# A change to a kernel

A Trainium2 kernel in raw Bass. Each change is traced through the code before it is run; then its result is given, and at the end why.

## The inputs

From the reference program:

~~~python
kernel_name = 'mk_adaln_d1_jaxref_r2_8c51b6'
~~~

The reference program's inputs, by name, type and shape:

~~~text
L0_attn_x: float32 [1, 8192, 512]
L0_attn_A: float32 [512, 16, 16]
L0_attn_Bm: float32 [512, 16]
L0_attn_Cm: float32 [512, 16]
L0_attn_Dm: float32 [512]
L0_attn_ln_w: float32 [512]
L0_attn_ln_b: float32 [512]
L0_attn_W_out: float32 [512, 512]
L0_attn_b_out: float32 [512]
L0_ffn_Win: float32 [512, 64]
L0_ffn_bin_: float32 [64]
L0_ffn_W1: float32 [64, 16]
L0_ffn_b1: float32 [64, 16]
L0_ffn_W2: float32 [64, 16]
L0_ffn_b2: float32 [64]
L0_ffn_Wout: float32 [64, 512]
L0_ffn_bout: float32 [512]
L0_c: float32 [1, 512]
L0_wmod: float32 [512, 3072]
~~~

## The kernel

This version passes the check below. Parts that the changes do not touch are left out, as marked.

~~~python
import numpy as np
import concourse.bass as bass
from concourse import mybir
from contextlib import ExitStack
P = 128
D = 512
T = 8192
NS = 16
L = P
NC = T // L
GC = P // NS
NG = D // GC
HALVES = 2
HG = NG // HALVES
HD = D // HALVES
OCT = HG // 8
LEVELS = 7
PW = L
H0 = L - NC
SCANS = 6
STEPS = LEVELS * OCT
SSTEPS = SCANS * OCT
HSTEPS = STEPS + SSTEPS
QB = D // P
M = 64
INNER = 16
EPS = 1e-5
TPS = 4
NT = NC // TPS
TPU = 2
NU = NC // TPU
UW = TPU * P
XS = 8
FP = 2
LAG = 4
RELU_RING = 4
XR = 14
XC = 6
CB = 8
NB = NC // CB
MOD_STEP = 8
LNB = 4
LNA = 8
BDR = 4
BW = 4 * NS
QD = range(0, P, BW)
def adaln_ssm_kernel(nc, x_in, A_in, Bm_in, Cm_in, Dm_in, lnw_in, lnb_in, Wo_in, bo_in,
                     Win_in, bin_in, W1_in, b1_in, W2_in, b2_in, Wout_in, bout_in, c_in, wmod_in, out):
    f32 = mybir.dt.float32
    bf16 = mybir.dt.bfloat16
    ALU = mybir.AluOpType
    ACT = mybir.ActivationFunctionType
    AX = mybir.AxisListType
    kscr = nc.dram_tensor("kernel_taps", [D, 2 * L], f32, kind="Internal").ap()
    x_t = x_in[0].rearrange("(c p) d -> p c d", p=P)
    out_t = out[0].rearrange("(c p) d -> p c d", p=P)
    ctx = ExitStack()
    with ctx:
        def sb(name, shape, dt=f32):
            return ctx.enter_context(nc.sbuf_tensor(name, shape, dt))
        def sem(name):
            return ctx.enter_context(nc.semaphore(name))
        XY = sb("XY", [P, NB, D // 2, CB, 2])
        def column(c):
            return XY[:, c // CB, :, c % CB, :]
        def rows_of(ap):
            return ap.rearrange("p (i a) -> p i a", a=2)
        def pair_of(i):
            return XY[:, :, i, :, :].rearrange("p b c a -> p b (c a)")
        def channel(d):
            return XY[:, :, d // 2, :, d % 2]
        def flat_block(b):
            return XY[:, b, :, :, :].rearrange("p i c a -> p (i c a)")
        A0 = sb("arenaA", [P, 8736])
        PV = A0[:, 0:HG * 144].rearrange("p (g w) -> p g w", w=144)
        WP = A0[:, 4608:4608 + HG * 129].rearrange("p (g w) -> p g w", w=129)
        C0 = sb("arenaC", [P, 8192])
        BDs = C0[:, 0:2048].rearrange("p (r g m) -> p r g m", r=BDR, g=8)
        BDTs = C0[:, 2048:4096].rearrange("p (r g m) -> p r g m", r=BDR, g=8)
        UR = C0[:, 4096:5120]
        ROWS = sb("ROWS", [P, 4, D])
        ident = sb("ident", [P, P])
        bcs = sb("bcs", [P, 256])
        mask8 = sb("mask8", [P, GC])
        par = sb("par", [P, 2])
        par4 = sb("par4", [P, 4])
        ST = sb("ST", [P, 3, NC])
        ccol = sb("ccol", [P, QB])
        DmT = sb("DmT", [P, QB])
        cbsb = sb("cbsb", [P, 2 * QB])
        lnwb = sb("lnwb", [P, 2 * QB])
        bs6 = sb("bs6", [P, 4, 6])
        half_neg = sb("half_neg", [P, 8])
        CA1, SA, GA, GB = (ROWS[:, i, :] for i in range(4))
        mean_x, rstd_x, nmr_x = (ST[:, i, :] for i in range(3))
        wm = [flat_block(4 + i // 2)[:, (i % 2) * 2048:(i % 2 + 1) * 2048].rearrange("p (k n) -> p k n", k=QB) for i in range(6)]
        crep = GB.rearrange("p (k m) -> p k m", k=4)
        bcn = bcs[:, 0:128]
        CST = bcs[:, 0:128]
        BCT = bcs[:, 128:256]
        CM = UR.rearrange("p (g c) -> p g c", c=4 * GC)
        Uring = C0[:, 5120:6144].rearrange("p (r w) -> p r w", r=2)
        ktz = C0[:, 6144:6656].rearrange("p (b w) -> p b w", b=2)
        BDH = UR.rearrange("p (r h c) -> p r h c", r=2, h=GC)
        Tring = C0[:, 5120:8192].rearrange("p (r h i) -> p r h i", r=3, h=GC)
        xst = [C0[:, 5120 + r * D:5120 + (r + 1) * D] for r in range(XC)]
        xst += [flat_block(NB - 1)[:, r * D:(r + 1) * D] for r in range(XR - XC)]
        def slot(c):
            return c % XR if c < NC - 2 else c - (NC - 2)
        def turn(c):
            return 16 * (c // XR + 1) if c < NC - 2 else 16 * ((NC - 3) // XR + 2)
        ktu = C0[:, 6656:6912].rearrange("p (b w) -> p b w", b=2)
        ktsa = C0[:, 6912:7168].rearrange("p (b w) -> p b w", b=2)
        kts = C0[:, 7168:7424]
        zT = A0[:, 0:2048].rearrange("p (r q t) -> p r q t", r=2, q=QB)
        x2T = A0[:, 2048:3072].rearrange("p (q t) -> p q t", q=QB)
        hatX = A0[:, 3072:4096].rearrange("p (t d) -> p t d", t=TPU)
        rr = A0[:, 4096:5120].rearrange("p (r t) -> p r t", r=RELU_RING)
        gS = GA.rearrange("p (r t) -> p r t", r=2)
        hatY = C0[:, 0:1024].rearrange("p (t d) -> p t d", t=TPU)
        xr = [C0[:, 1024 * i:1024 * (i + 1)].rearrange("p (t d) -> p t d", t=TPU) for i in (1, 4, 5, 6, 7)]
        xr += [A0[:, 1024 * i:1024 * (i + 1)].rearrange("p (t d) -> p t d", t=TPU) for i in range(5, 8)]
        WoN = C0[:, 0:2048].rearrange("p (o d) -> p o d", o=QB)
        WoT = C0[:, 2048:4096].rearrange("p (q d) -> p q d", q=QB)
        Grow = CA1
        tmp = SA
        b1row, b2row = C0[:, 0:512], C0[:, 512:1024]
        part = C0[:, 1024:1280].bitcast(bf16)
        WoutN = C0[:, 1280:1792]
        WoutS = GB
        WinS = sb("WinS", [P, QB, M])
# ... lines 132 to 136 left out
        SB = b1f[:, 128:192]
# ... lines 138 to 149 left out
        PS = ctx.enter_context(nc.psum_tensor("PS", [P, 8, 512], f32))
        def pv_ps(r):
            return PS[:, 2 * r:2 * r + 2, :].rearrange("p b (s w) -> p (b s) w", w=128)
        def w_ps(r):
            return PS[:, 4 + r, :].rearrange("p (g w) -> p g w", w=64)
        S = {}
        for name in ("consts", "ident_r", "ld_c", "ld_bc", "ld_A", "ld_small", "silu_r", "crep_r", "mod_mm", "mod_ev",
                     "bct_mm", "bct_ev", "par_r", "v0_r", "w0_r",
                     "bn_r", "rst_r", "xh_r", "dchain", "pchain", "em_r", "pick_r", "cst_mm", "cst_ev", "parca_r", "suf_r",
                     "ksa_r", "ktt_mm", "ktt_ev", "yb_mm", "yb_ev", "sv_r",
                     "bdp_r", "bdt_r", "lvl_mm", "lvl_ev", "scan_h", "cm_r", "kz_r", "k_mm", "w128_mm", "w128_ev", "kt_r", "k_saved",
                     "ut_mm", "ut_ev", "u_mm", "u_ev", "bdh_r", "o_mm", "t_mm", "y_ev", "bz_r",
                     "ld_wo", "wo_tr", "wo_ev", "ld_w", "prep_r", "prep_mm",
                     "ty_mm", "gelu_r", "o1_mm", "x2_r", "yst", "yr_r", "yh_r", "x2st", "x2rs", "xh2_r", "tx_mm", "xT_r",
# ... lines 164 to 167 left out
        t_ld = [sem(f"t_ld{r}") for r in range(3)]
        xc_ld = [sem(f"xc_ld{r}") for r in range(XS)]
        x_st = [sem(f"x_st{r}") for r in range(XS)]
        MOD_ORDER = [1, 0, 4, 3, 2, 5]
        H_A, H_B = range(INNER // 2), range(INNER // 2, INNER)
        def tiles_of(n):
            return range(NC * n // STEPS, NC * (n + 1) // STEPS)
        block = ctx.enter_context(nc.Block())
        @block.sync
        def _(sp):
            with nc.allow_non_contiguous_dma(reason="columns of a few hundred elements"):
                sp.dma_start(ccol[:, :], c_in[0].rearrange("(k p) -> p k", p=P)).then_inc(S["ld_c"], 16)
                sp.dma_start(bcn[0:64, :], Bm_in.rearrange("(g c) n -> g (c n)", c=GC)).then_inc(S["ld_bc"], 16)
                sp.dma_start(bcn[64:128, :], Cm_in.rearrange("(g c) n -> g (c n)", c=GC)).then_inc(S["ld_bc"], 16)
                wv = wmod_in.rearrange("(k p) n -> p k n", p=P)
            Av = A_in.rearrange("(g c) n m -> (c n) g m", c=GC)
            def load_A(half):
                sp.dma_start(PV[:, :, PW:PW + NS], Av[:, half * HG:(half + 1) * HG, :]).then_inc(S["ld_A"], 16)
            load_A(0)
            with nc.allow_non_contiguous_dma(reason="columns of a few hundred elements"):
                sp.dma_start(DmT[:, :], Dm_in.rearrange("(k p) -> p k", p=P)).then_inc(S["ld_small"], 16)
                sp.dma_start(lnwb[:, 0:QB], lnw_in.rearrange("(k p) -> p k", p=P)).then_inc(S["ld_small"], 16)
                sp.dma_start(lnwb[:, QB:], lnb_in.rearrange("(k p) -> p k", p=P)).then_inc(S["ld_small"], 16)
            def load_x(c):
                if c >= XR:
                    sp.wait_ge(S["xh_r"], (c - XR if c < NC - 2 else NC - 8 + slot(c)) + 1)
                sp.dma_start(xst[slot(c)], x_t[:, c, :]).then_inc(x_ld[slot(c)], 16)
            for c in range(NC):
                load_x(c)
                if c >= XR - 1 and (c - XR + 1) % 3 == 0 and (c - XR + 1) // 3 < 6:
# ... lines 198 to 200 left out
            def load_last_weights(g):
                with nc.allow_non_contiguous_dma(reason="columns of a few hundred elements"):
                    if g == 1:
                        sp.wait_ge(S["lvl_mm"], HALVES * HSTEPS)
                        sp.dma_start(WoN, Wo_in.rearrange("(o p) d -> p o d", p=P)).then_inc(S["ld_wo"], 16)
                    if g == 4:
                        sp.dma_start(WinS[:, :, :], Win_in.rearrange("(q p) m -> p q m", p=P)).then_inc(S["ld_w"], 16)
                    if g in (5, 6):
                        rows = slice(64 * (g - 5), 64 * (g - 4))
                        for dst, src in ((W1c, W1_in), (b1c, b1_in), (W2c, W2_in)):
                            sp.dma_start(dst[rows, :], src).then_inc(S["ld_w"], 16)
                    if g in (7, 8):
                        rows = slice(64 * (g - 7), 64 * (g - 6))
                        sp.dma_start(b2c[rows, :], b2_in.rearrange("(m a) -> m a", a=1)).then_inc(S["ld_w"], 16)
                        sp.dma_start(binc[rows, :], bin_in.rearrange("(m a) -> m a", a=1)).then_inc(S["ld_w"], 16)
                    if g == 11:
                        sp.wait_ge(S["wo_tr"], QB)
                        sp.dma_start(b1row, bo_in.partition_broadcast(P)).then_inc(S["ld_w"], 16)
                        sp.dma_start(b2row, bout_in.partition_broadcast(P)).then_inc(S["ld_w"], 16)
                    if g in (12, 13):
                        sp.dma_start(WoutN[64 * (g - 12):64 * (g - 11), :], Wout_in).then_inc(S["ld_w"], 16)
            for half in range(HALVES):
                if half:
                    sp.wait_ge(S["o_mm"], half * HG)
                    sp.wait_ge(S["bdh_r"], half * HG)
                    load_A(half)
                sp.wait_ge(S["kt_r"], 2 * (half + 1))
                sp.dma_start(kscr[half * HD:(half + 1) * HD, :].rearrange("(b p) w -> p b w", p=P), ktz).then_inc(S["k_saved"], 16)
                sp.wait_ge(S["k_saved"], 16 * (half + 1))
                sp.wait_ge(S["u_mm"], 8 * (half + 1))
                sp.wait_ge(S["yb_mm"], half + 1)
                for g in range(HG):
                    n = half * HG + g
                    if n >= 3:
                        sp.wait_ge(S["t_mm"], n - 2)
                    row = (half * HG + g) * GC
                    src = bass.AP(kscr.tensor, row * 2 * L, [[1, P], [2 * L, GC], [1, L]])
                    sp.dma_start(Tring[:, n % 3, :, :], src).then_inc(t_ld[n % 3], 16)
                    if half == HALVES - 1:
                        load_last_weights(g)
            sp.wait_ge(S["t_mm"], NG)
            sp.wait_ge(S["bdh_r"], NG)
            def load_unit(u):
                sp.dma_start(xr[u % XS], x_t[:, u * TPU:(u + 1) * TPU, :]).then_inc(xc_ld[u % XS], 16)
            for u in range(XS):
                if u == 0:
                    sp.wait_ge(S["prep_r"], 2)
                load_unit(u)
            for u in range(NU):
                b = u % XS
                sp.wait_ge(S["x3_r"], TPU * (u + 1))
                sp.dma_start(out_t[:, u * TPU:(u + 1) * TPU, :], xr[b]).then_inc(x_st[b], 16)
                if u + XS < NU:
                    sp.wait_ge(x_st[b], 16 * (u // XS + 1))
                    load_unit(u + XS)
            for b in range(XS):
                sp.wait_ge(x_st[b], 16 * ((NU - 1 - b) // XS + 1))
        @block.gpsimd
        def _(gp):
            nch = [0]
            def chain(ins):
                nch[0] += 1
                ins.then_inc(S["pchain"], 1)
                gp.wait_ge(S["pchain"], nch[0])
# ... lines 265 to 268 left out
            gp.memset(ones_bf[:, :], 1.0).then_inc(S["consts"], 1)
            chain(gp.memset(mask8[:, :], 1.0))
            chain(gp.affine_select(out=mask8[:, :], in_=mask8[:, :], compare_op=ALU.is_ge, fill=0.0, base=0,
                                   pattern=[[-NS, GC]], channel_multiplier=1))
            gp.affine_select(out=mask8[:, :], in_=mask8[:, :], compare_op=ALU.is_ge, fill=0.0, base=NS - 1,
                             pattern=[[NS, GC]], channel_multiplier=-1).then_inc(S["consts"], 1)
            gp.wait_ge(S["consts"], 3)
            def rstd_of(var, mean, rstd, nmr, w, done):
                chain(gp.tensor_scalar(rstd, var, EPS, 0.0, ALU.add, ALU.add))
                chain(gp.tensor_tensor(rstd, rstd, half_neg[:, 0:w], ALU.pow))
                chain(gp.tensor_tensor(nmr, mean, rstd, ALU.mult))
                gp.tensor_scalar(nmr, nmr, -1.0, 0.0, ALU.mult, ALU.add).then_inc(done, 1)
            def power_blocks(half, n):
                step = half * HSTEPS + n
# ... lines 283 to 286 left out
                if step >= BDR:
                    gp.wait_ge(S["lvl_mm"], step - BDR + 1)
                    gp.wait_ge(S["bdt_r"], step - BDR + 1)
                src = PV[:, 8 * (n % OCT):8 * (n % OCT) + 8, PW:PW + NS].unsqueeze(2).to_broadcast([P, 8, 4, NS])
                msk = par4[:, :].unsqueeze(1).unsqueeze(3).to_broadcast([P, 8, 4, NS])
                gp.tensor_tensor(BDs[:, step % BDR, :, :].rearrange("p g (a m) -> p g a m", m=NS), src, msk,
                                 ALU.mult).then_inc(S["bdp_r"], 1)
            gp.wait_ge(S["par_r"], 6)
            for half in range(HALVES):
                base = half * HSTEPS
                for n in range(STEPS):
                    power_blocks(half, n)
                    if half == 0:
                        for c in tiles_of(n):
                            c1 = 0 if c == 0 else c + 2
                            if c1 % LNB == 0 and c1 < NC:
                                gp.wait_ge(S["bn_r"], c1 + LNB)
                                cc = slice(c1, c1 + LNB)
                                rstd_of(rstd_x[:, cc], mean_x[:, cc], rstd_x[:, cc], nmr_x[:, cc], LNB, S["rst_r"])
                    if half == 0 and n == STEPS - 4:
                        gp.wait_ge(S["cst_mm"], 1)
                        chain(gp.memset(suffix, 1.0))
                        gp.affine_select(out=suffix, in_=suffix, compare_op=ALU.is_ge, fill=0.0, base=0,
                                         pattern=[[-1, P]], channel_multiplier=1).then_inc(S["suf_r"], 1)
                    if n == STEPS - 2:
                        if half == 0:
                            gp.wait_ge(S["bct_ev"], 1)
                        else:
                            gp.wait_ge(S["o_mm"], half * HG)
                        chain(gp.memset(CM, 0.0))
                        for m in range(4):
                            cb = BCT[:, 64 + half * HG + m:64 + (half + 1) * HG:4].unsqueeze(2).to_broadcast([P, HG // 4, GC])
                            gp.tensor_tensor(CM[:, m::4, GC * m:GC * m + GC], cb,
                                             mask8[:, :].unsqueeze(1).to_broadcast([P, HG // 4, GC]), ALU.mult).then_inc(S["cm_r"], 1)
                if half == 0:
                    gp.wait_ge(S["xh_r"], NC)
                else:
                    gp.wait_ge(S["t_mm"], half * HG)
                gp.memset(ktz, 0.0).then_inc(S["kz_r"], 1)
                for i in range(OCT):
                    power_blocks(half, STEPS + i)
                gp.wait_ge(S["k_mm"], half + 1)
                gp.memset(BDH[:, :, :, 0:1], 0.0).then_inc(S["bz_r"], 1)
                for i in range(OCT, SSTEPS):
                    power_blocks(half, STEPS + i)
                for g in range(HG):
                    n = half * HG + g
                    if g % 8 == 0:
                        gp.wait_ge(S["scan_h"], half * SSTEPS + SSTEPS - OCT + g // 8 + 1)
                    if g >= 2:
                        gp.wait_ge(S["o_mm"], n - 1)
                    gp.tensor_tensor(BDH[:, g % 2, :, 1:NC], PV[:, g, H0:H0 + NC - 1].unsqueeze(1).to_broadcast([P, GC, NC - 1]),
                                     mask8[:, :].unsqueeze(2).to_broadcast([P, GC, NC - 1]), ALU.mult).then_inc(S["bdh_r"], 1)
            def rstd_y(v):
                gp.wait_ge(S["yst"], v + 1)
                if v >= 2:
                    gp.wait_ge(S["yh_r"], TPS * (v - 1))
                rstd_of(mvy[:, :, 1], mvy[:, :, 0], sy[:, v % 2, 0, :], sy[:, v % 2, 1, :], TPS, S["yr_r"])
            def residual(u):
                gp.wait_ge(xc_ld[u % XS], 16 * (u // XS + 1))
                for t in range(TPU):
                    c = TPU * u + t
                    chain(gp.tensor_scalar(tmp, xr[u % XS][:, t, :], rstd_x[:, c:c + 1], nmr_x[:, c:c + 1], ALU.mult, ALU.add))
                    chain(gp.tensor_tensor(tmp, tmp, Grow, ALU.mult))
                    gp.tensor_tensor(xr[u % XS][:, t, :], xr[u % XS][:, t, :], tmp, ALU.add).then_inc(S["xres_r"], 1)
                    gp.wait_ge(S["xres_r"], c + 1)
            gp.wait_ge(S["prep_r"], 2)
            rstd_y(0)
            residual(0)
            rstd_y(1)
            residual(1)
            for u in range(NU):
                gp.wait_ge(S["x2st"], u + 1)
                if u >= 2:
# ... lines 361 to 364 left out
                    rstd_y(u // 2 + 2)
                if u + 2 < NU:
                    residual(u + 2)
        @block.scalar
        def _(act):
            act.wait_ge(S["ld_c"], 16)
            act.activation(ccol[:, :], ccol[:, :], ACT.Silu).then_inc(S["silu_r"], 1)
            act.wait_ge(S["bct_mm"], 1)
            act.activation(BCT, PS[:, 7, 0:128], ACT.Copy).then_inc(S["bct_ev"], 1)
            act.wait_ge(S["bct_ev"], 1)
            def normalise_x(c):
                act.wait_ge(S["rst_r"], c // LNB + 1)
                if c % CB == 0 and 4 <= c // CB < 7:
                    act.wait_ge(S["mod_mm"], 2 * (c // CB - 3))
                if c == NC - CB:
                    act.wait_ge(S["xh_r"], NC - CB)
                act.activation(column(c), rows_of(xst[slot(c)]), ACT.Identity, scale=rstd_x[:, c:c + 1],
                               bias=nmr_x[:, c:c + 1]).then_inc(S["xh_r"], 1)
            for half in range(HALVES):
                base = half * HSTEPS
                if half:
                    act.wait_ge(S["o_mm"], half * HG)
                    act.wait_ge(S["bdh_r"], half * HG)
                act.activation(PV[:, :, PW - 1], BCT[:, half * HG:(half + 1) * HG], ACT.Copy).then_inc(S["v0_r"], 1)
                act.activation(WP[:, :, L], BCT[:, 64 + half * HG:64 + (half + 1) * HG], ACT.Copy).then_inc(S["v0_r"], 1)
                for c in tiles_of(0) if half == 0 else ():
                    normalise_x(c)
                for n in range(STEPS):
                    if half == 0 and n + 1 < STEPS:
                        for c in tiles_of(n + 1):
                            normalise_x(c)
                    k, o, r, w = n // OCT, n % OCT, (base + n) % 2, 2 ** (n // OCT)
                    if half == 0 and n == STEPS - 4:
                        act.wait_ge(S["cst_mm"], 1)
                        act.activation(CST, PS[:, 6, 0:128], ACT.Copy).then_inc(S["cst_ev"], 1)
                    act.wait_ge(S["lvl_mm"], base + n + 1)
                    act.activation(PV[:, 8 * o:8 * o + 8, PW:PW + NS], pv_ps(r)[:, :, w:w + NS], ACT.Copy)
                    act.activation(PV[:, 8 * o:8 * o + 8, PW - 2 * w:PW - w], pv_ps(r)[:, :, 0:w], ACT.Copy)
                    act.activation(WP[:, 8 * o:8 * o + 8, L + 1 - 2 * w:L + 1 - w], w_ps(r)[:, :, 0:w], ACT.Copy).then_inc(S["lvl_ev"], 1)
                act.wait_ge(S["w128_mm"], half + 1)
                act.activation(WP[:, :, 0], PS[:, 5, 0:HG], ACT.Copy).then_inc(S["w128_ev"], 1)
                for q in range(8):
                    n = 8 * half + q
# ... lines 408 to 413 left out
                    if q == 5:
                        act.wait_ge(S["ktt_mm"], half + 1)
                        act.activation(kts, PS[:, 4, HD:2 * HD], ACT.Copy).then_inc(S["ktt_ev"], 1)
                act.wait_ge(S["yb_mm"], half + 1)
                act.wait_ge(S["sv_r"], half + 1)
                act.activation(PV[:, :, 0:GC], PS[:, 5, HD:2 * HD].rearrange("p (g h) -> p g h", h=GC), ACT.Copy).then_inc(S["yb_ev"], 1)
                for i in range(SSTEPS):
                    k, o, n = i // OCT, i % OCT, base + STEPS + i
                    r = n % 2
                    act.wait_ge(S["lvl_mm"], n + 1)
                    act.activation(PV[:, 8 * o:8 * o + 8, PW:PW + NS], pv_ps(r)[:, :, NC:NC + NS], ACT.Copy).then_inc(S["lvl_ev"], 1)
            def yhat(u):
                v = u * TPU // TPS
                act.wait_ge(S["yr_r"], v + 1)
                if u >= 1:
                    act.wait_ge(S["ty_mm"], 2 * u)
                for t in range(TPU):
                    i = (u * TPU + t) % TPS
                    act.activation(rows_of(hatY[:, t, :]), column(u * TPU + t), ACT.Identity, scale=sy[:, v % 2, 0, i:i + 1],
                                   bias=sy[:, v % 2, 1, i:i + 1]).then_inc(S["yh_r"], 1)
            def gelu(u):
                if u >= 2:
                    act.wait_ge(S["o1_mm"], TPU * (u - 1))
                for q in range(QB):
                    act.wait_ge(S["ty_mm"], 2 * u + q // 2 + 1)
                    act.activation(zT[:, u % 2, q, :].rearrange("p (t i) -> p t i", i=P),
                                   PS[:, q // 2, (q % 2) * UW:(q % 2 + 1) * UW].rearrange("p (t i) -> p t i", i=P)[:, :, ::-1],
                                   ACT.Gelu, scale=lnwb[:, q:q + 1], bias=lnwb[:, QB + q:QB + q + 1]).then_inc(S["gelu_r"], 1)
            def xhat2(u):
                act.wait_ge(S["x2rs"], u + 1)
                if u >= 1:
                    act.wait_ge(S["tx_mm"], 2 * u)
                for t in range(TPU):
                    act.activation(hatX[:, t, :], xr[u % XS][:, t, :], ACT.Identity, scale=s2[:, u % 2, 0, t:t + 1],
                                   bias=s2[:, u % 2, 1, t:t + 1]).then_inc(S["xh2_r"], 1)
            def x2_columns(u, bs):
                if u >= 1:
                    act.wait_ge(S["s_mm"], u)
                for b in bs:
                    act.wait_ge(S["tx_mm"], 2 * u + b + 1)
                    act.activation(x2T[:, 2 * b:2 * b + 2, :].rearrange("p q t -> p (q t)"), PS[:, 4, :],
                                   ACT.Copy).then_inc(S["xT_r"], 1)
            def relus(p, hs):
                act.wait_ge(S["s_mm"], FP * (p + 1))
                for h in hs:
                    n = INNER * p + h
                    if n >= RELU_RING:
                        act.wait_ge(S["ffn_r"], n - RELU_RING + 1)
                    act.activation(rr[:, h % RELU_RING, :], PS[:, 5, 0:FP * P], ACT.Relu, scale=W1c[:, h:h + 1],
                                   bias=b1c[:, h:h + 1]).then_inc(S["relu_r"], 1)
# ... lines 464 to 486 left out
        def _(dve):
            nch = [0]
            def chain(ins):
                nch[0] += 1
                ins.then_inc(S["dchain"], 1)
                dve.wait_ge(S["dchain"], nch[0])
            dve.wait_ge(S["silu_r"], 1)
            dve.tensor_copy(crep, ccol[:, :].unsqueeze(2).to_broadcast([P, QB, P])).then_inc(S["crep_r"], 1)
            dve.wait_ge(S["consts"], 3)
            for e in range(2):
                dve.reduce_sum(par[:, e:e + 1], mask8[:, e::2], AX.X).then_inc(S["par_r"], 1)
            for e in range(4):
                dve.reduce_sum(par4[:, e:e + 1], mask8[:, e::4], AX.X).then_inc(S["par_r"], 1)
            dve.wait_ge(S["par_r"], 6)
            dve.reduce_sum(em[:, 0:GC], ident[:, :].rearrange("p (j c) -> p c j", c=GC), AX.X).then_inc(S["em_r"], 1)
            dve.reduce_sum(em[:, GC:], ident[:, :].rearrange("p (j c) -> p j c", c=GC), AX.X).then_inc(S["em_r"], 1)
            dve.wait_ge(S["em_r"], 2)
            dve.tensor_copy(spread.rearrange("p (c n) -> p c n", n=NS), em[:, 0:GC].unsqueeze(2).to_broadcast([P, GC, NS])).then_inc(S["pick_r"], 1)
            def mod_rows(which):
                for i in which:
# ... lines 507 to 535 left out
            def stats_x(c):
                dve.wait_ge(x_ld[slot(c)], turn(c))
                if c >= 4:
                    dve.wait_ge(S["bn_r"], c - 3)
                chain(dve.bn_stats(bs6[:, c % 4, :], xst[slot(c)]))
                dve.bn_aggr(ST[:, 0:2, c], bs6[:, c % 4, :]).then_inc(S["bn_r"], 1)
            def power_mats(half, n):
                step = half * HSTEPS + n
                if step >= BDR:
                    dve.wait_ge(S["lvl_mm"], step - BDR + 1)
                dve.wait_ge(S["bdp_r"], step + 1)
                dve.transpose(BDTs[:, step % BDR, :, :], BDs[:, step % BDR, :, :]).then_inc(S["bdt_r"], 1)
            def y_out(n, g):
                dve.wait_ge(S["t_mm"], n + 1)
                if g == 0:
                    dve.wait_ge(S["yb_ev"], n // HG + 1)
                i = n * GC // 2
                for a in range(2):
                    dst = XY[:, :, i:i + GC // 2, :, a].rearrange("p b i c -> p i b c")
                    src = PS[:, g % 4, :].rearrange("p (i a b c) -> p a i b c", a=2, b=NB, c=CB)[:, a, :, :, :]
                    row = PV[:, g, a:GC:2].unsqueeze(2).unsqueeze(3).to_broadcast([P, GC // 2, NB, CB])
                    ins = dve.tensor_tensor(dst, src, row, ALU.add)
                ins.then_inc(S["y_ev"], 1)
            def split_row(row, dst, k):
                up = PS[:, 7, :]
                if k < 2:
                    chain(dve.tensor_copy(part, row))
                    chain(dve.tensor_copy(up, part))
                    chain(dve.scalar_tensor_tensor(out=row, in0=up, scalar=em[:, k:k + 1], in1=row, op0=ALU.mult, op1=ALU.add))
                else:
                    chain(dve.tensor_scalar(dst, row, em[:, 2:3], None, ALU.mult))
# ... lines 567 to 596 left out
            for half in range(HALVES):
                base = half * HSTEPS
                for n in range(STEPS):
# ... lines 600 to 603 left out
                    if half == 0:
# ... lines 605 to 609 left out
                        if n == MOD_STEP + 12:
                            dve.tensor_tensor(picked.rearrange("p (s j) -> p s j", j=NS), casa[:, :].unsqueeze(2).to_broadcast([P, 2 * QB, NS]),
                                              em[:, GC:].unsqueeze(1).to_broadcast([P, 2 * QB, NS]), ALU.mult).then_inc(S["pick_r"], 1)
                for i in range(OCT):
                    power_mats(half, STEPS + i)
                if half == 0:
                    dve.wait_ge(S["cst_ev"], 1)
                    for a in range(2):
                        dve.tensor_scalar(parca[:, a, :], CST[:, 0:NG], par[:, a:a + 1], None, ALU.mult).then_inc(S["parca_r"], 1)
                dve.wait_ge(S["lvl_ev"], base + STEPS)
                sums = SB[:, half * HG:(half + 1) * HG]
                for o in range(OCT):
                    ins = dve.reduce_sum(sums[:, 8 * o:8 * o + 8], PV[:, 8 * o:8 * o + 8, 0:L], AX.X)
                chain(ins)
                dve.tensor_tensor(sums, sums, CST[:, NG + half * HG:NG + (half + 1) * HG], ALU.mult).then_inc(S["sv_r"], 1)
                dve.wait_ge(S["k_mm"], half + 1)
                dve.wait_ge(S["kz_r"], half + 1)
# ... lines 627 to 630 left out
                for b in range(2):
                    dve.tensor_scalar(ktz[:, b, 0:L], ktu[:, b, :], casa[:, 2 * half + b:2 * half + b + 1], None, ALU.mult).then_inc(S["kt_r"], 1)
                for b in range(2):
                    dve.tensor_scalar(ktsa[:, b, :], ktu[:, b, :], casa[:, QB + 2 * half + b:QB + 2 * half + b + 1], None,
                                      ALU.mult).then_inc(S["ksa_r"], 1)
                dve.wait_ge(S["parca_r"], 2)
                dve.wait_ge(S["sv_r"], half + 1)
# ... lines 638 to 660 left out
                for g in range(HG):
                    if half == HALVES - 1 and 7 <= g < 7 + QB:
                        q = g - 7
                        dve.wait_ge(S["wo_tr"], q + 1)
                        dve.tensor_tensor(WoT[:, q, :], PS[:, 6 + q % 2, :], GA, ALU.mult).then_inc(S["wo_ev"], 1)
                    y_out(half * HG + g, g)
                    if half == HALVES - 1:
# ... lines 668 to 715 left out
            def second_residual(u):
                for t in range(TPU):
                    n = TPU * u + t
                    x3 = xr[u % XS][:, t, :]
                    dve.wait_ge(S["o2_mm"], n + 1)
                    dve.wait_ge(S["xh2_r"], n + 1)
                    dve.tensor_tensor(x3, x3, PS[:, 6 + t, :], ALU.add).then_inc(S["x3_r"], 1)
            dve.wait_ge(S["y_ev"], NG)
            y_stats(0, range(TPS))
            y_stats(1, range(TPS))
# ... lines 726 to 740 left out
        def _(pe):
# ... lines 742 to 746 left out
            def mod_row(i):
                j = MOD_ORDER[i]
                pe.wait_ge(ld_wm[j], 16)
                if i:
                    pe.wait_ge(S["mod_ev"], i)
                for k in range(QB):
                    mm = pe.matmul(PS[:, 6 + i % 2, :], crep[:, k, :], wm[i][:, k, :], start=(k == 0), stop=(k == QB - 1))
                mm.then_inc(S["mod_mm"], 1)
            for half in range(HALVES):
                base = half * HSTEPS
                pe.wait_ge(S["v0_r"], 2 * (half + 1))
                if half:
                    pe.wait_ge(S["y_ev"], half * HG)
                for n in range(STEPS):
                    k, o, r, w = n // OCT, n % OCT, (base + n) % 2, 2 ** (n // OCT)
# ... lines 762 to 764 left out
                    if half == 0 and n == STEPS - 6:
                        pe.wait_ge(S["pick_r"], 2)
                        pe.matmul(PS[:, 6, 0:128], spread, picked, start=True, stop=True).then_inc(S["cst_mm"], 1)
                    pe.wait_ge(S["bdt_r"], base + n + 1)
                    if base + n >= 2:
                        pe.wait_ge(S["lvl_ev"], base + n - 1)
                    for j in range(8):
# ... lines 772 to 775 left out
                        for e in QD:
                            mm = pe.matmul(w_ps(r)[e:e + BW, j, 0:w], BDs[e:e + BW, b, j, :], WP[e:e + BW, g, L + 1 - w:L + 1],
                                           start=True, stop=True)
                    mm.then_inc(S["lvl_mm"], 1)
                pe.wait_ge(S["lvl_ev"], base + STEPS)
                pe.wait_ge(S["cm_r"], 4 * (half + 1))
                for b in range(2):
                    for m in range(4):
                        for e in range(4):
                            g = (4 * b + e) * 4 + m
                            mm = pe.matmul(PS[32 * e:32 * e + 32, 4, b * P:(b + 1) * P], CM[:, g, :], PV[:, g, 0:L],
                                           start=(m == 0), stop=(m == 3))
                mm.then_inc(S["k_mm"], 1)
                pe.wait_ge(S["bdt_r"], base + STEPS + OCT)
                for g in range(HG):
                    for e in QD:
                        mm = pe.matmul(PS[e:e + BW, 5, g:g + 1], BDs[e:e + BW, (base + STEPS + g // 8) % BDR, g % 8, :],
                                       WP[e:e + BW, g, L:L + 1], start=True, stop=True)
                mm.then_inc(S["w128_mm"], 1)
                def input_mats(q):
                    n = 8 * half + q
                    if q >= 2:
                        pe.wait_ge(S["ut_ev"], n - 1)
                    for i in range(4):
                        mm = pe.transpose(PS[:, 6 + q % 2, i * P:(i + 1) * P], PV[:, 4 * q + i, 0:L], ident[:, :])
                    mm.then_inc(S["ut_mm"], 1)
                if half == 0:
                    pe.wait_ge(S["cst_ev"], 1)
                    pe.wait_ge(S["xh_r"], NC)
                input_mats(0)
                for q in range(8):
# ... lines 807 to 812 left out
                    for i in range(4):
                        for e in range(4):
                            d = (half * HG + 4 * q + i) * GC + 2 * e
                            mm = pe.matmul(PS[32 * e:32 * e + 32, q % 4, i * P:(i + 1) * P],
                                           Uring[:, q % 2, i * P + 32 * e:i * P + 32 * e + 32], pair_of(d // 2),
                                           start=True, stop=True)
                    mm.then_inc(S["u_mm"], 1)
                    if q == 4:
                        pe.wait_ge(S["ksa_r"], 2 * (half + 1))
                        for b in range(2):
                            mm = pe.transpose(PS[:, 4, HD + b * P:HD + (b + 1) * P], ktsa[:, b, :], ident[:, :])
                        mm.then_inc(S["ktt_mm"], 1)
                pe.wait_ge(S["ktt_ev"], half + 1)
                pe.wait_ge(S["suf_r"], 1)
                pe.matmul(PS[:, 5, HD:2 * HD], suffix, kts, start=True, stop=True).then_inc(S["yb_mm"], 1)
                pe.wait_ge(S["u_ev"], 8 * half + 6)
                for i in range(SSTEPS):
# ... lines 830 to 835 left out
                    for j in range(8):
                        g = 8 * o + j
                        for e in QD:
                            mm = pe.matmul(pv_ps(n % 2)[e:e + BW, j, 0:NS + NC], BDTs[e:e + BW, n % BDR, j, :],
                                           PV[e:e + BW, g, H0:PW + NS], start=True, stop=True)
                    mm.then_inc(S["lvl_mm"], 1)
                pe.wait_ge(S["scan_h"], (half + 1) * SSTEPS)
                pe.wait_ge(S["w128_ev"], half + 1)
                for g in range(HG):
                    n = half * HG + g
                    if half == HALVES - 1 and 6 <= g < 6 + QB:
                        q = g - 6
                        pe.wait_ge(S["ld_wo"], 16)
                        if q >= 2:
                            pe.wait_ge(S["wo_ev"], q - 1)
                        for o in range(QB):
                            mm = pe.transpose(PS[:, 6 + q % 2, o * P:(o + 1) * P], WoN[:, o, q * P:(q + 1) * P], ident[:, :])
                        mm.then_inc(S["wo_tr"], 1)
                    if half == HALVES - 1 and g == 18:
                        pe.wait_ge(S["ld_w"], 16 * 15)
                        for r in range(2):
                            for q in range(QB):
                                mm = pe.matmul(PS[64 * r:64 * r + 64, 5, 0:1], WinS[:, q, :], cbsb[:, 4 + q:5 + q], start=(q == 0), stop=(q == QB - 1))
                        mm.then_inc(S["prep_mm"], 1)
                    if g >= 4:
                        pe.wait_ge(S["y_ev"], n - 3)
                    pe.wait_ge(S["bdh_r"], n + 1)
                    if g == 0:
                        pe.wait_ge(S["bz_r"], half + 1)
                    pe.matmul(PS[:, g % 4, :], WP[:, g, 0:L], BDH[:, g % 2, :, :], start=True, stop=False,
                              skip_group_check=True).then_inc(S["o_mm"], 1)
                    pe.wait_ge(t_ld[n % 3], 16 * (n // 3 + 1))
                    for h in range(GC):
                        for a in range(0, P, 64):
                            mm = pe.matmul(PS[a:a + 64, g % 4, h * NC:(h + 1) * NC], Tring[:, n % 3, h, a:a + 64], channel(n * GC + h),
                                           start=False, stop=(h == GC - 1), skip_group_check=True)
                    mm.then_inc(S["t_mm"], 1)
            pe.wait_ge(S["wo_ev"], QB)
            pe.wait_ge(S["y_ev"], NG)
            pe.wait_ge(S["prep_r"], 2)
            def t_y(u, b):
                pe.wait_ge(S["yh_r"], TPU * (u + 1))
                if u >= 1:
                    pe.wait_ge(S["gelu_r"], QB * (u - 1) + 2 * (b + 1))
                for q in (2 * b, 2 * b + 1):
                    for t in range(TPU):
                        i = (q % 2) * UW + t * P
                        mm = pe.transpose(PS[:, b, i:i + P], hatY[:, t, q * P:(q + 1) * P], ident[:, :])
                mm.then_inc(S["ty_mm"], 1)
            def out1(u, t, qs):
                n = TPU * u + t
                if qs[0] == 0:
                    pe.wait_ge(S["gelu_r"], QB * (u + 1))
                    if u >= 1:
                        pe.wait_ge(S["x2_r"], n - TPU + 1)
                for q in qs:
                    pe.matmul(PS[:, 2 + t, :], zT[:, u % 2, q, t * P:(t + 1) * P], WoT[:, q, :], start=(q == 0), stop=False)
                if qs[-1] == QB - 1:
                    pe.matmul(PS[:, 2 + t, :], ones_bf[0:3, :], bias1[0:3, :], start=False, stop=True).then_inc(S["o1_mm"], 1)
            def t_x(u, b):
                pe.wait_ge(S["xh2_r"], TPU * (u + 1))
                if 2 * u + b >= 1:
                    pe.wait_ge(S["xT_r"], 2 * u + b)
                for q in (2 * b, 2 * b + 1):
                    for t in range(TPU):
                        i = (q % 2) * UW + t * P
                        mm = pe.transpose(PS[:, 4, i:i + P], hatX[:, t, q * P:(q + 1) * P], ident[:, :])
                mm.then_inc(S["tx_mm"], 1)
            def s_prod(u):
                pe.wait_ge(S["xT_r"], 2 * (u + 1))
                if u >= FP:
                    pe.wait_ge(S["relu_r"], INNER * (u // FP))
                for q in range(QB):
                    for a in range(2):
                        x = x2T[:, q, :].rearrange("p (t a i) -> p a t i", a=2, i=M)[:, a, :, :]
                        mm = pe.matmul(PS[M * a:M * a + M, 5, (u % FP) * P:(u % FP + 1) * P], WinS[:, q, :], x,
                                       start=(q == 0), stop=(q == QB - 1))
                mm.then_inc(S["s_mm"], 1)
            def out2(u):
                pe.wait_ge(S["ffn_r"], INNER * (u // FP + 1))
                if u >= 1:
                    pe.wait_ge(S["x3_r"], TPU * u)
                for t in range(TPU):
                    i = (u % FP) * P + t * M
                    for a in range(2):
                        pe.matmul(PS[M * a:M * a + M, 6 + t, :], gS[M * a:M * a + M, (u // FP) % 2, i:i + M], WoutS[M * a:M * a + M, :],
                                  start=True, stop=False)
                for t in range(TPU):
                    pe.matmul(PS[:, 6 + t, :], ones_bf[0:3, :], bias2[0:3, :], start=False, stop=True).then_inc(S["o2_mm"], 1)
            t_y(0, 0)
            t_y(0, 1)
            for u in range(NU + LAG):
# ... lines 928 to 946 left out
                if u % 2 == 0 and 2 <= u <= NU:
                    s_prod(u - 1)
def scan_add(dve, S, PV, pv_ps, half, base, i, ALU):
    k, o, n = i // OCT, i % OCT, base + STEPS + i
    w = 2 ** k
    dve.wait_ge(S["lvl_ev"], n + 1)
    st = PV[:, 8 * o:8 * o + 8, H0 + w:H0 + NC]
    dve.tensor_tensor(st, st, pv_ps(n % 2)[:, :, 0:NC - w], ALU.add).then_inc(S["scan_h"], 1)
_INS = ['L0_attn_x', 'L0_attn_A', 'L0_attn_Bm', 'L0_attn_Cm', 'L0_attn_Dm', 'L0_attn_ln_w', 'L0_attn_ln_b',
        'L0_attn_W_out', 'L0_attn_b_out', 'L0_ffn_Win', 'L0_ffn_bin_', 'L0_ffn_W1', 'L0_ffn_b1', 'L0_ffn_W2',
        'L0_ffn_b2', 'L0_ffn_Wout', 'L0_ffn_bout', 'L0_c', 'L0_wmod']
def kernel(**inputs):
# ... lines 959 to 964 left out
    for name in _INS:
        a = _np.ascontiguousarray(inputs[name])
        arrays[f"in_{name}"] = a
        args.append(nc.dram_tensor(f"in_{name}", a.shape, _mybir.dt.from_np(a.dtype), kind="ExternalInput").ap())
    res = nc.dram_tensor("out_0", (1, T, D), _mybir.dt.float32, kind="ExternalOutput").ap()
# ... lines 970 to 973 left out
~~~

## The check

Each version is built for the chip and then run in the instruction-level simulator with its race detector on. The run must end, and the outputs must be finite and agree with the reference within bounds. A version can fail by a data race, a semaphore race, a deadlock, NaN or inf, wrong values, a read of memory that it has not written, or a refusal by the build. The simulator fills memory that was never written with NaN and refuses most reads of bytes that still belong to an earlier tile.

## Change 1, to the kernel above

~~~diff
--- before.py
+++ after.py
@@ -51,7 +51,7 @@
     ALU = mybir.AluOpType
     ACT = mybir.ActivationFunctionType
     AX = mybir.AxisListType
-    kscr = nc.dram_tensor("kernel_taps", [D, 2 * L], f32, kind="Internal").ap()
+    kscr = nc.dram_tensor("kernel_taps", [D // 2, 2 * L, 2], f32, kind="Internal").ap()
     x_t = x_in[0].rearrange("(c p) d -> p c d", p=P)
     out_t = out[0].rearrange("(c p) d -> p c d", p=P)
     ctx = ExitStack()
@@ -101,8 +101,8 @@
         CM = UR.rearrange("p (g c) -> p g c", c=4 * GC)
         Uring = C0[:, 5120:6144].rearrange("p (r w) -> p r w", r=2)
         ktz = C0[:, 6144:6656].rearrange("p (b w) -> p b w", b=2)
-        BDH = UR.rearrange("p (r h c) -> p r h c", r=2, h=GC)
-        Tring = C0[:, 5120:8192].rearrange("p (r h i) -> p r h i", r=3, h=GC)
+        BDH = UR.rearrange("p (r h c) -> p r h c", r=4, h=4)
+        Tring = C0[:, 5120:8192].rearrange("p (r h i a) -> p r h i a", r=3, h=GC // 2, a=2)
         xst = [C0[:, 5120 + r * D:5120 + (r + 1) * D] for r in range(XC)]
         xst += [flat_block(NB - 1)[:, r * D:(r + 1) * D] for r in range(XR - XC)]
         def slot(c):
@@ -225,17 +225,22 @@
                     sp.wait_ge(S["bdh_r"], half * HG)
                     load_A(half)
                 sp.wait_ge(S["kt_r"], 2 * (half + 1))
-                sp.dma_start(kscr[half * HD:(half + 1) * HD, :].rearrange("(b p) w -> p b w", p=P), ktz).then_inc(S["k_saved"], 16)
-                sp.wait_ge(S["k_saved"], 16 * (half + 1))
+                with nc.allow_non_contiguous_dma(reason="taps of two channels side by side"):
+                    for b in range(2):
+                        first = (half * 2 + b) * M
+                        for a in range(2):
+                            sp.dma_start(kscr[first:first + M, 0:L, a], ktz[a:P:2, b, 0:L]).then_inc(S["k_saved"], 16)
+                tail = kscr[half * P:(half + 1) * P, L:2 * L, :].rearrange("i w a -> i (w a)").rearrange("i (b x) -> i b x", b=2)
+                sp.dma_start(tail, ktz[:, :, L:2 * L]).then_inc(S["k_saved"], 16)
+                sp.wait_ge(S["k_saved"], 80 * (half + 1))
                 sp.wait_ge(S["u_mm"], 8 * (half + 1))
                 sp.wait_ge(S["yb_mm"], half + 1)
                 for g in range(HG):
                     n = half * HG + g
                     if n >= 3:
                         sp.wait_ge(S["t_mm"], n - 2)
-                    row = (half * HG + g) * GC
-                    src = bass.AP(kscr.tensor, row * 2 * L, [[1, P], [2 * L, GC], [1, L]])
-                    sp.dma_start(Tring[:, n % 3, :, :], src).then_inc(t_ld[n % 3], 16)
+                    src = bass.AP(kscr.tensor, n * GC * 2 * L, [[2, P], [4 * L, GC // 2], [1, 2 * L]])
+                    sp.dma_start(Tring[:, n % 3, :, :, :].rearrange("p h i a -> p h (i a)"), src).then_inc(t_ld[n % 3], 16)
                     if half == HALVES - 1:
                         load_last_weights(g)
             sp.wait_ge(S["t_mm"], NG)
@@ -333,10 +338,10 @@
                     n = half * HG + g
                     if g % 8 == 0:
                         gp.wait_ge(S["scan_h"], half * SSTEPS + SSTEPS - OCT + g // 8 + 1)
-                    if g >= 2:
-                        gp.wait_ge(S["o_mm"], n - 1)
-                    gp.tensor_tensor(BDH[:, g % 2, :, 1:NC], PV[:, g, H0:H0 + NC - 1].unsqueeze(1).to_broadcast([P, GC, NC - 1]),
-                                     mask8[:, :].unsqueeze(2).to_broadcast([P, GC, NC - 1]), ALU.mult).then_inc(S["bdh_r"], 1)
+                    if g >= 4:
+                        gp.wait_ge(S["o_mm"], n - 3)
+                    gp.tensor_tensor(BDH[:, g % 4, :, 1:NC], PV[:, g, H0:H0 + NC - 1].unsqueeze(1).to_broadcast([P, 4, NC - 1]),
+                                     par4[:, :].unsqueeze(2).to_broadcast([P, 4, NC - 1]), ALU.mult).then_inc(S["bdh_r"], 1)
             def rstd_y(v):
                 gp.wait_ge(S["yst"], v + 1)
                 if v >= 2:
@@ -857,18 +862,24 @@
                             for q in range(QB):
                                 mm = pe.matmul(PS[64 * r:64 * r + 64, 5, 0:1], WinS[:, q, :], cbsb[:, 4 + q:5 + q], start=(q == 0), stop=(q == QB - 1))
                         mm.then_inc(S["prep_mm"], 1)
-                    if g >= 4:
-                        pe.wait_ge(S["y_ev"], n - 3)
-                    pe.wait_ge(S["bdh_r"], n + 1)
                     if g == 0:
                         pe.wait_ge(S["bz_r"], half + 1)
-                    pe.matmul(PS[:, g % 4, :], WP[:, g, 0:L], BDH[:, g % 2, :, :], start=True, stop=False,
-                              skip_group_check=True).then_inc(S["o_mm"], 1)
+                    if g % 2 == 0:
+                        if g >= 4:
+                            pe.wait_ge(S["y_ev"], n - 2)
+                        pe.wait_ge(S["bdh_r"], n + 2)
+                        for i in range(2):
+                            for e in range(2):
+                                gi, ci = g + e, slice(256 * (i ^ e), 256 * (i ^ e) + 256)
+                                ri = slice(BW * (i ^ e), BW * (i ^ e) + BW)
+                                mm = pe.matmul(PS[:, gi % 4, ci], WP[ri, gi, 0:L], BDH[ri, gi % 4, :, :], start=True, stop=False,
+                                               skip_group_check=True)
+                        mm.then_inc(S["o_mm"], 2)
                     pe.wait_ge(t_ld[n % 3], 16 * (n // 3 + 1))
                     for h in range(GC):
                         for a in range(0, P, 64):
-                            mm = pe.matmul(PS[a:a + 64, g % 4, h * NC:(h + 1) * NC], Tring[:, n % 3, h, a:a + 64], channel(n * GC + h),
-                                           start=False, stop=(h == GC - 1), skip_group_check=True)
+                            mm = pe.matmul(PS[a:a + 64, g % 4, h * NC:(h + 1) * NC], Tring[:, n % 3, h // 2, a:a + 64, h % 2],
+                                           channel(n * GC + h), start=False, stop=(h == GC - 1), skip_group_check=True)
                     mm.then_inc(S["t_mm"], 1)
             pe.wait_ge(S["wo_ev"], QB)
             pe.wait_ge(S["y_ev"], NG)
~~~

### Trace

1. The diff, hunk by hunk.
 - `kscr` becomes `[D // 2, 2 * L, 2]`, i.e. [256, 256, 2] in DRAM.
 - `BDH` is recut as 4 slots × 4 blocks × 64 columns of `UR`. `Tring` is recut as 3 × 4 pairs × 128 × 2.
 - On sync, one tap DMA becomes four strided ones plus a zero tail. The `k_saved` wait becomes `80 * (half + 1)`, and the `Tring` load has a new source pattern.
 - On gpsimd, the `BDH` write uses slot `g % 4`, mask `par4`, and the wait `o_mm >= n - 3`.
 - On PE, each pair of groups gets four K=64 matmuls into banks `g % 4` and `(g+1) % 4`, with `then_inc(S["o_mm"], 2)`. The waits are `y_ev >= n - 2` and `bdh_r >= n + 2`. The tap matmuls index `Tring` by `h // 2` and `h % 2`.

2. Do the tap stores place channels properly? Channel `half*256 + b*128 + p` should be pair `half*128 + b*64 + p//2`, parity `p % 2`. `first = (half * 2 + b) * M` gives 0, 64, 128, 192. `ktz[a:P:2, b, 0:L]` has 64 partitions of parity a, stepped in dim 0, which is where a DMA takes its partitions. Both shapes are [64, 128]. Each DMA has 8192 four-byte runs over 16 engines, 512 each, below 65,535. The placement is right.

3. Does the tail cover positions L..2L-1? It is `[128, 256]` split into `[128, 2, 128]`, matching `ktz[:, :, L:2 * L]`, which holds the zeros of `gp.memset(ktz, 0.0)`. For each half, all 128 pairs are covered. Five DMAs raise `k_saved` by 80, so the waits at 80 and 160 can pass only with all of them complete. No partial total is trusted. `kt_r` orders the stores after the DVE writes, and the DVE first waited for `kz_r`.

4. Does the load read the intended taps? The source offset is `n*2048 + 2p + 512h + x` with x = 2i + a, so it reads pair 4n + h, position p + i, parity a. The greatest inner offset is 254 + 255 = 509, inside the pair's 512. `Tring[..., h // 2, a:a + 64, h % 2]` is channel `n*8 + h`, the same as `channel(n * GC + h)`. `Tring` slots are still 1024 columns, and `t_mm >= n - 2` still protects slot n % 3. This closes.

5. Is the `BDH` mask right? `par4[p, e]` sums `mask8[:, e::4]`, so it is 1 where (p//16) % 4 == e. Rows 0–63 then hold blocks 0–3 and rows 64–127 hold blocks 4–7 in the same 256 columns. The matmuls send rows `64*(i^e)` to columns `256*(i^e)`, so block h lands at h*64, as before. `par4` was finished before `gp.wait_ge(S["par_r"], 6)`. Column 0 of all four slots is zeroed by the memset `BDH[:, :, :, 0:1]`, and PE waits for `bz_r` at g = 0.

6. Can a `BDH` slot be overwritten early? g = 4 (n = 4) needs `o_mm >= 1`; the first increment is to 2, after groups 0 and 1. g = 5 needs 2, the same. g = 31 in half 1 (n = 63) needs 60, reached when the pair 58, 59 has ended. TensorE completes matmuls in program order, so the last matmul's increment covers all four. Half 1 starts its slots after gpsimd's `o_mm >= 32`.

7. Is there a deadlock? PE at g = 4 wants `bdh_r >= 6`; gpsimd's g = 5 wants `o_mm >= 2`, already given. PE also wants `y_ev >= 2`, which needs `t_mm` 2, issued earlier. At n = 62, `y_ev >= 60` needs `t_mm >= 60`, also earlier. No cycle appears. Total `o_mm` is 32 per half, so the waits for `half * HG` are met. The Trainium skill's overview says compute semaphores go by 1; whether a step of 2 is refused does not follow from that line with certainty.

8. Does PE write a bank that DVE is reading? At g = 4 PE writes banks 0 and 1 while DVE may read banks 2 and 3 for groups 2 and 3; `y_ev >= 2` has released groups 0 and 1. At g = 2 it uses banks 2 and 3, whose scan products were consumed before `scan_h` reached its full count. This closes.

9. Do row tiles meet in one bank? Issue order is (rows 0, bank g), (rows 64, bank g+1), (rows 64, bank g), (rows 0, bank g+1). The exchange keeps neighbours in different banks or the same row tile. The third follows the second on the same row tile, and the second starts just after the first with equal length, so overlap of first and third in bank g is at most a small risk.

10. What happens to the written-bits? All four matmuls carry `start=True`. For g = 0:
 - i=0, e=0 writes bank 0 columns 0:256 and sets their bits.
 - i=0, e=1 writes bank 1 columns 256:512.
 - i=1, e=0 writes bank 0 columns 256:512, again with `start=True`.
 The PSUM page of the Trainium skill says such a matmul clears the bits of the whole 2 KiB bank on every quadrant it writes, here all four, leaving the data. Bank 0 then has bits set only on 256:512. By the fourth matmul, bank 1 has them only on 0:256.

11. Does anything need those bits? The next matmuls are `start=False` into `PS[a:a + 64, g % 4, h * NC:(h + 1) * NC]`. For g = 0, h = 0 the target is columns 0:64, whose bits are clear, so the tap product overwrites the carried-state product instead of adding. The same holds for h = 1, 2, 3. For g = 1 the lost half is h = 4..7. In the former code one `start=True` covered all 512 columns, so every bit was set. `skip_group_check=True` suppresses an objection to the open group.

12. Is the lost term zero? It is `WP` times the scanned states, nonzero for every chunk column but 0. `y_out` copies the bank plus a row into `XY`, so half the channels lack the inter-chunk state contribution. All 64 groups are hit alike, up to g = 31 of half 1. The values stay finite.

13. Weighing. DMA layout, rings and waits close. The bit clearing in steps 10–11 occurs on every schedule and has no line against it. Lesser risks are the increment of 2 and the row-tile nearness of step 9. The omitted parts are not needed for this finding. The forecast is finite outputs that disagree with the reference.

Verdict before the run: it gives wrong values (chance of passing: 13 in 100).

### Result

The version failed with a data race.

~~~text
PsumBankConflict: PSUM bank conflict (core 0): PE WRITE(PS) and the earlier PE WRITE(PS) both use PSUM bank 0, partitions 0-31, and nothing orders them: the earlier instruction is PE instruction #1566 and engine PE is only synchronized with PE instructions through #1565. PSUM collision: two Tensor Engine matmuls from different row tiles (stationary operands at SBUF partitions 0 and 64, tiling mode 64x128) write the same PSUM bank quadrant (partitions 0-127 and 0-127) without ordering. The PE array runs different row tiles of one tiling mode concurrently; on trn2 this is NRT error 1004 (PSUM_COLLISION) at 4 or more fp32 columns per matmul and silently wrong sums at 1-2 columns.
Prior Instruction I-8439 :  PE Matmult wait:S[bdh_r]>=2 out=[dt.float32@PS_set:[[4096, 128], [1, 256]]] in=[dt.float32@arenaC_set+4096:[[8192, 64], [1, 256]], dt.float32@arenaA_set+4608:[[8736, 64], [1, 128]]] start_tensor_calc=True stop_tensor_calc=False tile_size=(64, 128) tile_position=(0, 0) 
Current Instruction I-8441 :  PE Matmult out=[dt.float32@PS_set+256:[[4096, 128], [1, 256]]] in=[dt.float32@arenaC_set+528384:[[8192, 64], [1, 256]], dt.float32@arenaA_set+563712:[[8736, 64], [1, 128]]] start_tensor_calc=True stop_tensor_calc=False tile_size=(64, 128) tile_position=(64, 0) 
~~~

## Why change 1 failed

Another version passed the same check. Against the failing version (the hunks that bear on the fault; 3 others are left out):

~~~diff
--- before.py
+++ after.py
@@ -339,7 +339,7 @@
                     if g % 8 == 0:
                         gp.wait_ge(S["scan_h"], half * SSTEPS + SSTEPS - OCT + g // 8 + 1)
                     if g >= 4:
-                        gp.wait_ge(S["o_mm"], n - 3)
+                        gp.wait_ge(S["o_mm"], 4 * ((n - 4) // 2 + 1))
                     gp.tensor_tensor(BDH[:, g % 4, :, 1:NC], PV[:, g, H0:H0 + NC - 1].unsqueeze(1).to_broadcast([P, 4, NC - 1]),
                                      par4[:, :].unsqueeze(2).to_broadcast([P, 4, NC - 1]), ALU.mult).then_inc(S["bdh_r"], 1)
             def rstd_y(v):
@@ -869,12 +869,13 @@
                             pe.wait_ge(S["y_ev"], n - 2)
                         pe.wait_ge(S["bdh_r"], n + 2)
                         for i in range(2):
+                            if i:
+                                pe.wait_ge(S["o_mm"], 2 * n + 2)
                             for e in range(2):
                                 gi, ci = g + e, slice(256 * (i ^ e), 256 * (i ^ e) + 256)
                                 ri = slice(BW * (i ^ e), BW * (i ^ e) + BW)
-                                mm = pe.matmul(PS[:, gi % 4, ci], WP[ri, gi, 0:L], BDH[ri, gi % 4, :, :], start=True, stop=False,
-                                               skip_group_check=True)
-                        mm.then_inc(S["o_mm"], 2)
+                                pe.matmul(PS[:, gi % 4, ci], WP[ri, gi, 0:L], BDH[ri, gi % 4, :, :], start=True, stop=False,
+                                          skip_group_check=True).then_inc(S["o_mm"], 1)
                     pe.wait_ge(t_ld[n % 3], 16 * (n // 3 + 1))
                     for h in range(GC):
                         for a in range(0, P, 64):
~~~

The message names I-8439 and I-8441. At g = 0 the loops issue rows 0–63 into bank 0 columns 0:256, rows 64–127 into bank 1, rows 64–127 into bank 0 columns 256:512, then rows 0–63 into bank 1. The lines are `ri = slice(BW * (i ^ e), BW * (i ^ e) + BW)` and `PS[:, gi % 4, ci]`. The first and third are different row tiles of one 64x128 mode, both write all four quadrants of bank 0, and no wait stands between them. Disjoint columns do not help. The second and fourth meet likewise in bank 1 (likely, not named).

The deciding rule is in the message and in the Trainium skill (PSUM page): software must order different row tiles of one tiling mode that write one bank and quadrant.

The repair gives each matmul `then_inc(S["o_mm"], 1)` and waits for `2 * n + 2` before `i = 1`. At n = 0 that is 2, so both first matmuls have completed. At n = 62 it is 126. This is real ordering. Four increments per pair also turn the `BDH` wait into `4 * ((n - 4) // 2 + 1)`.

A chip would be harmed too: the page measures error 1004 from 4 fp32 columns, and each matmul here writes 256. The kernel before the change used one full-height matmul per group for this product, so the product had no row tiles.

The trace in hindsight. Step 9 had the exact pair and dropped it: "overlap of first and third in bank g is at most a small risk". It took the issue pattern and equal lengths as an order. The waits on `bz_r` (g = 0), `y_ev` (g >= 4) and `bdh_r` all stand before the four matmuls, and nothing separates `i = 0` from `i = 1`. The in-order completion used in step 6 orders the ends of matmuls, not their writes while row tiles run together, and the PSUM page excepts exactly this case. Two slices at partitions 0 and 64 with one `gi % 4` showed the collision.

Steps 10–13 ranked the bit clearing first as certain. The passing version keeps `start=True` on all four matmuls, and no printed hunk of it alters the `start=False` taps, yet its values were accepted. So the check did not bear out the forecast of wrong values; the PSUM page's whole-bank clearing still speaks against those lines on a chip (not run). Step 7 left the increment of 2 open; the build accepted it.

To carry over. When a matmul is split over K into row tiles, list each bank's writers with their start partitions; two row tiles of one mode in the same bank and quadrant need a completion wait or an explicit drain between them, even with disjoint columns and another matmul in between.
